# A change to a kernel

A Trainium2 kernel in raw Bass. Each change is traced through the code before it is run; then its result is given, and at the end why.

## The inputs

From the reference program:

~~~python
kernel_name = 'mk_xattn_ffn_d1_seqx_r8_e41e6f'
_drawn_inputs = setup_inputs
def setup_inputs(seed: int=0):
    np.random.seed(seed)
    _w = jnp.asarray
    def _rec_inputs():
        import jax
        import jax.numpy as jnp
        _rk = jax.random.key(seed)
        x = 7.22e-05 + 1 * jax.random.normal(jax.random.fold_in(_rk, 1), (32, 64, 256), jnp.float32)
        _lenS = 64 - jax.random.randint(jax.random.fold_in(_rk, 7), (32,), 0, max(1, 64 // 4) + 1, jnp.int32)
        _lenS2 = 64 - jax.random.randint(jax.random.fold_in(_rk, 8), (32,), 0, max(1, 64 // 4) + 1, jnp.int32)
        _ctx_2048P = jax.random.normal(jax.random.fold_in(_rk, 11), (32, 16, 256), jnp.float32)
        _ctx_2048c = jax.random.dirichlet(jax.random.fold_in(_rk, 511), 0.3 * jnp.ones((16,), jnp.float32), (32, 64))
        _ctx_2048t = jnp.einsum('bsk,bkd->bsd', _ctx_2048c, _ctx_2048P)
        _ctx_2048t = _ctx_2048t * jax.lax.rsqrt(jnp.mean(jnp.square(_ctx_2048t)) + 1e-12) * 0.953939
        ctx_2048 = 4.13588e-05 + 0.999923 * (_ctx_2048t + 0.3 * jax.random.normal(jax.random.fold_in(_rk, 611), (32, 64, 256), jnp.float32))
        return (x, ctx_2048)
    x, ctx_2048 = _rec_inputs()
    def _L0_xattn_setup():
        import jax, jax.numpy as jnp
        import numpy as np
        N_HEAD = 8
        key = jax.random.key(seed)
        k1, k2, k3 = jax.random.split(key, 3)
        b, d, m = (4, 128, 256)
        c, n = (128, 256)
        q = jax.random.normal(k1, (b, d, m), dtype=jnp.float32)
        k = jax.random.normal(k2, (d // d * b, d, n), dtype=jnp.float32).reshape(b, d, n)
        v = jax.random.normal(k3, (b, c, n), dtype=jnp.float32)
        return {'q': q, 'k': k, 'v': v}
    _L0_xattn_all = _L0_xattn_setup()
    _L0_xattn_in = {k: v for k, v in _L0_xattn_all.items() if k in ()}
    del _L0_xattn_all
    def _L0_ffn_setup():
        import jax, jax.numpy as jnp
        import numpy as np
        NUM_EXPERTS = 8
        TOP_K = 2
        EMB = 256
        MLP = 512
        B, S = (4, 128)
        key = jax.random.key(seed)
        ks = jax.random.split(key, 5)
        scale_x = 1.0
        return {'x': jax.random.normal(ks[0], (B, S, EMB), dtype=jnp.float32), 'gate_kernel': jax.random.normal(ks[1], (EMB, NUM_EXPERTS), dtype=jnp.float32) / np.sqrt(EMB), 'w0_kernel': jax.random.normal(ks[2], (NUM_EXPERTS, EMB, MLP), dtype=jnp.float32) / np.sqrt(EMB), 'w1_kernel': jax.random.normal(ks[3], (NUM_EXPERTS, EMB, MLP), dtype=jnp.float32) / np.sqrt(EMB), 'wo_kernel': jax.random.normal(ks[4], (NUM_EXPERTS, MLP, EMB), dtype=jnp.float32) / np.sqrt(MLP)}
    _L0_ffn_all = _L0_ffn_setup()
    _L0_ffn_in = {k: v for k, v in _L0_ffn_all.items() if k in ('gate_kernel', 'w0_kernel', 'w1_kernel', 'wo_kernel')}
    del _L0_ffn_all
    return {'x': x, 'ctx_2048': ctx_2048, 'L0_ffn_gate_kernel': _L0_ffn_in['gate_kernel'], 'L0_ffn_w0_kernel': _L0_ffn_in['w0_kernel'], 'L0_ffn_w1_kernel': _L0_ffn_in['w1_kernel'], 'L0_ffn_wo_kernel': _L0_ffn_in['wo_kernel']}
def setup_inputs(seed=0):
    import zlib
    import numpy as np
    out = dict(_drawn_inputs(seed))
    spreads = {}
    factors = {}
    for name, (base, spread) in spreads.items():
        noise = np.random.default_rng([zlib.crc32(name.encode()), seed]).standard_normal(out[name].shape)
        drawn = base * np.exp(spread * noise) if base else spread * noise
        out[name] = jnp.asarray(drawn.astype(out[name].dtype))
    for name, factor in factors.items():
        out[name] = (out[name] * factor).astype(out[name].dtype)
    return out
~~~

## The kernel

This version passes the check below. Parts that the changes do not touch are left out, as marked.

~~~python
import concourse.bass as bass
from concourse import mybir
from contextlib import ExitStack
def xattn_ffn_kernel(nc, x, ctx_in, gate_w, w0, w1, wo, out):
    f32 = mybir.dt.float32
    f16 = mybir.dt.float16
    bf16 = mybir.dt.bfloat16
    i32 = mybir.dt.int32
    u32 = mybir.dt.uint32
    ALU = mybir.AluOpType
    ACT = mybir.ActivationFunctionType
    AX = mybir.AxisListType
    P = 128
    B, S, M = x.shape
    HD = 8
    T = B * S // P
    ST = T // 2
    G = P // HD
    PAIRS = G // 2
# ... lines 20 to 23 left out
    MXP = 2
# ... lines 25 to 27 left out
    LEAD = 16
    TURN = 2
    STEPS = T * PAIRS
    PTN = 8
# ... lines 32 to 35 left out
    E, _, F = w0.shape
    TOPK = 2
    KC, FC = M // P, F // P
    NT = B * S * TOPK // P + E - 1
    PAY = 3
    WSCALE = 2.0 ** 12
    W_LOADS = 3 * E
    UNITS = ST + 1
    unit_tiles = [(2 * m, 2 * m + 1) for m in range(ST - 2)] + [(T - 2,), (T - 4, T - 3), (T - 1,)]
    rows_at = {(2 * m + 5, 6): m for m in range(ST - 3)}
    logits_at = {(2 * m + 6, 0): m for m in range(ST - 3)}
    rows_at[T - 1, 1] = ST - 3
    logits_at[T - 1, 4] = ST - 3
# ... lines 49 to 55 stand in the diff
    for i in range(-LEAD, STEPS):
        t, p = i // PAIRS, i % PAIRS
# ... lines 58 to 72 left out
    with ctx:
        def sb(name, shape, dt=f32):
            return ctx.enter_context(nc.sbuf_tensor(name, shape, dt))
        def sem(name):
            return ctx.enter_context(nc.semaphore(name))
        def tile_of(a, t):
            rows = a.rearrange("b r m -> (b r) m")[P * t:P * t + P]
            return rows.rearrange("(p hd) m -> hd p m", p=PAIRS)
# ... lines 81 to 86 left out
        ROW0 = 1
# ... lines 88 to 90 left out
        q_sb = sb("q_sb", [P, T, M])
# ... lines 92 to 112 left out
        Q = [sb(f"Q{i}", [P, PAIRS, 2, M], f16) for i in range(3)]
        K = [sb(f"K{i}", [P, PAIRS, 2, M], bf16) for i in range(3)]
# ... lines 115 to 118 left out
        pt = sb("pt", [P, PTN, 2, M])
# ... lines 120 to 131 left out
        iota_t = sb("iota_t", [P, NT], f16)
        token1 = sb("token1", [P, T], f16)
        spare = sb("spare", [P, T, E], f16)
        spare_own = sb("spare_own", [P, E], f16)
        spare_any = sb("spare_any", [E, 1], f16)
        spare_diag = sb("spare_diag", [E, E], f16)
        spare_of = sb("spare_of", [P, E])
        expert_c = sb("expert_c", [P, NT])
# ... lines 140 to 150 stand in the diff
        norm = sb("norm", [P, T])
        wts = sb("wts", [P, TOPK, T])
        pay = sb("pay", [P, PAY, TOPK, T], f16)
        counts = res.rearrange("p u m -> p (u m)").rearrange("p (a t e) -> p a t e", a=4, t=T)
        A, cnt, before_t = counts[:, 0:TOPK], counts[:, 2], counts[:, 3]
        last = Q[2].rearrange("p j u m -> p (j u m)").bitcast(f32).rearrange("p (a u m) -> p a u m", a=4, u=2)
# ... lines 157 to 168 left out
        slot_f = sb("slot_f", [P, 2, TOPK, T])
        past_end = num.rearrange("p u m -> p (u m)")[:, 0:NT * E].rearrange("p (i e) -> p i e", e=E)
        expert_f = sb("expert_f", [P, NT])
        expert_of = sb("expert_of", [P, NT], i32)
        tok = sb("tok", [P, NT])
        empty = sb("empty", [P, NT])
        row_of = sb("row_of", [P, NT])
        wlow = sb("wlow", [P, NT])
# ... lines 177 to 184 stand in the diff
        told = rest[:, n_oh:(1 + PAY) * n_oh].rearrange("p (c k t i) -> p c k t i", c=PAY, k=TOPK, t=T)
        inter = [pt[:, i].rearrange("p u m -> p (u m)") for i in range(2)]
        sil = [pt[:, 2 + i].rearrange("p u m -> p (u m)") for i in range(2)]
        interT = [pt[:, 4 + i].rearrange("p u m -> p (u m)") for i in range(2)]
        xT = [pt[:, 6, i] for i in range(2)]
        gx = [pt[:, 7, i] for i in range(2)]
        y_sb = [rb[:, i] for i in range(2)]
        max_ps = [ctx.enter_context(nc.psum_tensor(f"max_ps{i}", [P, 2, 2, M], f32)) for i in range(2)]
        ring_ps = [ctx.enter_context(nc.psum_tensor(f"ring_ps{i}", [P, 2, M], f32)) for i in range(EXPS)]
        pv_ps = ctx.enter_context(nc.psum_tensor("pv_ps", [P, 2, M], f32))
        y_ps = [pv_ps, ring_ps[2]]
        x_in = [sem(f"x_in{i}") for i in range(ST)]
# ... lines 197 to 207 left out
        nbias_done = sem("nbias_done")
# ... lines 209 to 222 left out
        ring_read = sem("ring_read")
# ... lines 224 to 239 left out
        x2g_out = sem("x2g_out")
        rowl_out = sem("rowl_out")
# ... lines 242 to 250 stand in the diff
        zero_out = sem("zero_out")
        ln2 = sem("ln2")
# ... lines 253 to 256 left out
        top_chain = sem("top_chain")
        top_done = sem("top_done")
        gap_done = sem("gap_done")
        tables = sem("tables")
        norm_in = sem("norm_in")
        norm_done = sem("norm_done")
# ... lines 263 to 265 left out
        chain = sem("chain")
# ... lines 267 to 270 left out
        gidx_done = sem("gidx_done")
# ... lines 272 to 280 left out
        y_full = sem("y_full")
# ... lines 282 to 287 left out
        def bank(key):
            return ring_ps[slots[key] % EXPS]
# ... lines 290 to 316 left out
        def _(sp):
            def store_stack(g, k_too=True):
                if g >= 3:
                    sp.wait_ge(qk_in[g % 3], g // 3 * 64)
                for img, part, split in ((k_img, kpart, k_split), (q_img, qpart, q_split))[not k_too:]:
                    sp.wait_ge(split, g + 1)
                    for h in range(2):
                        half = slice(64 * h, 64 * h + 64)
                        for a in range(QPARTS):
                            r = 64 * h + HR // 2 * a
                            dst = img[g % 3, r:r + HR // 2].rearrange("(b d) (p n) -> (d p) b n", d=HD, p=PAIRS)
                            if img is k_img:
                                src = part[half].rearrange("r b u m -> r b (u m)")
                            else:
                                src = part[half, a:a + 1].rearrange("r o u m -> r o (u m)").broadcast_to([64, KPARTS, 2 * M])
                            sp.dma_start(dst, src).then_inc(stack_out, 16)
# ... lines 333 to 349 left out
            def store_rows(m):
                sp.wait_ge(ln2_done, m + 1)
                sp.dma_start(xrow_rows[m], normed[:, :, :]).then_inc(row_out, 16)
# ... lines 353 to 386 left out
            def load_rb(s):
                sp.wait_ge(rd_out, (s + 1) * 16)
                if s > 0:
                    sp.wait_ge(x2_done, s)
                sp.dma_start(rb.rearrange("p u m -> p (u m)"),
# ... lines 392 to 397 stand in the diff
            sp.dma_start(xrow[ROW0 - 1:ROW0, :], zero[0:1, :]).then_inc(zero_out, 16)
# ... lines 399 to 409 stand in the diff
                if par == 0:
# ... lines 411 to 414 left out
                        load_qk(s + 2)
# ... lines 416 to 434 stand in the diff
            sp.wait_ge(x2g_out, 16)
            sp.wait_ge(x2l_out, 32)
            sp.wait_ge(y_out, NT * 16)
        @block.gpsimd
        def _(g):
# ... lines 440 to 458 left out
            def split_q(s):
                q = q_sb[:, 2 * s:2 * s + 2, :]
                g.wait_ge(qna_done, 2 * s)
                g.tensor_copy(qpart[:, 0], q).then_inc(q_chain, 1)
                g.wait_ge(q_chain, s + 1)
                g.tensor_tensor(qpart[:, 1], q, qpart[:, 0], ALU.subtract).then_inc(q_split, 1)
# ... lines 465 to 474 left out
            def residual_norm(s):
# ... lines 476 to 481 left out
                for u in range(2):
                    last = g.tensor_scalar(normed[:, u, :], x2[:, u, :], mv2[:, u, 0:1], rstd2[:, u:u + 1],
                                           ALU.subtract, ALU.mult)
                last.then_inc(ln2_done, 1)
            def rsqrt(a, b, n):
                g.wait_ge(veps_done, n)
                g.tensor_tensor(rstd[:, a:b], veps[:, a:b], mhalf[:, a:b], ALU.pow).then_inc(rstd_done, 1)
            rsqrt(0, 2, 1)
            split_k(0)
            rsqrt(2, 4, 2)
            rsqrt(4, 6, 3)
            g.wait_ge(consts, 2)
            for q in range(4):
                o = HD * SLOT_OF_Q[q]
# ... lines 496 to 505 stand in the diff
            g.wait_ge(pool_fill, 4)
            g.affine_select(out=tri[:, :], in_=tri[:, :], compare_op=ALU.is_gt, fill=0.0,
                            base=0, pattern=[[1, P]], channel_multiplier=-1).then_inc(tables, 1)
            for dst, pattern, first, step in ((iota_e, [[1, E]], 0, 0), (iota_s, [[1, P]], 0, 0), (iota_t, [[P, NT]], 0, 0),
# ... lines 510 to 513 left out
            for q in range(4):
# ... lines 515 to 517 left out
                g.tensor_copy(unperm[:, 1, to].rearrange("r (j d) -> r j d", d=HD),
                              by_j[:, :, o + HD:o + HD + 1].broadcast_to([P, 4, HD])).then_inc(unperm_fill, 1)
# ... lines 520 to 522 left out
            def load_w0(e):
                g.dma_start(w0_sb[:, KC * e:KC * e + KC, :], w0_view[:, KC * e:KC * e + KC, :]).then_inc(w_in, 16)
# ... lines 525 to 527 left out
            def load_wo(e):
                if e < E // 2:
                    g.wait_ge(k_split, ST)
                    for m in range(ST):
                        g.wait_ge(ring_read, slots["v", m] + 1)
                g.dma_start(wo_sb[:, FC * e:FC * e + FC, :], wo_view[:, FC * e:FC * e + FC, :]).then_inc(w_in, 16)
            for m in (3, 4):
                split_k(m)
                split_q(m)
# ... lines 537 to 562 stand in the diff
            rsqrt_last(2, 3, 1)
# ... lines 564 to 569 left out
            for e in range(4):
# ... lines 571 to 582 stand in the diff
                    g.wait_ge(x_turned, sl.t - 1)
                g.sem_inc(pool_waited, 1)
                g.indirect_dma_start(gx[sl.par], None, xrow, bass.IndirectOffsetOnAxis(ap=gidx[sl.par][:, 0:1], axis=0)
                                     ).then_inc(gx_in[sl.par], 16)
            def scatter(sl):
# ... lines 588 to 590 left out
                g.indirect_dma_start(xacc, bass.IndirectOffsetOnAxis(ap=sidx[sl.par][:, 0:1], axis=0), y_sb[sl.par],
                                     None, compute_op=ALU.add).then_inc(y_out, 16)
# ... lines 593 to 607 left out
        def _(a):
            def evac_v(g):
# ... lines 610 to 615 left out
                a.activation(second, ps[:, :, 16:32].rearrange("p b (v d) -> p b v d", d=HD),
                             ACT.Copy).then_inc(ring_read, 1)
            def evac_max(t):
# ... lines 619 to 622 left out
                a.activation(mrow[:, t % 2, :], bank(("max", t))[0:2 * MXP * PAIRS, 0, 0:M // 2].bitcast(f16),
                             ACT.Copy).then_inc(ring_read, 1)
            def evac_rows(m):
                w = len(unit_tiles[m]) * M
                a.wait_ge(ring_full, slots["rows", m] + 1)
# ... lines 628 to 638 stand in the diff
                    a.wait_ge(pv_full, 2 * (i // 2 - 2) + 2)
                a.wait_ge(ring_full, slots[key] + 1)
                a.activation(pt[:, (2 * i + h) % PTN, :, :], bank(key)[:, :, :], ACT.Exp, scale=SCALE).then_inc(ring_read, 1)
            def evac_pv(t):
# ... lines 643 to 645 left out
                a.activation(pvs[:, :, t % 2, :], pv_ps[:, :, :], ACT.Copy).then_inc(pv_read, 1)
            def normalise(t):
                a.activation(q_sb[:, t, :], q_sb[:, t, :], ACT.Identity, bias=nbias[:, t:t + 1],
                             scale=rstd[:, t:t + 1]).then_inc(qna_done, 1)
            for t in range(6):
                a.dma_start(c_sb[:, t, :], tile_of(ctx_in, t)).then_inc(c_in[t // 2], 16)
# ... lines 652 to 655 left out
            for k in range(3):
                a.dma_start(K[k][IMG:IMG + MXP].rearrange("r p u m -> r (p u m)"), kc[0:16, :]).then_inc(kc_in, 16)
# ... lines 658 to 663 left out
            a.wait_ge(nbias_done, 1)
            for t in range(2, 4):
                normalise(t)
            a.wait_ge(nbias_done, 2)
            for t in range(4, 6):
                normalise(t)
# ... lines 670 to 675 stand in the diff
            evac_max(0)
            for i in range(STEPS):
# ... lines 678 to 682 left out
                if p == TURN and t + 1 < T:
# ... lines 684 to 692 stand in the diff
                    evac_logits(logits_at[t, p])
            evac_pv(T - 1)
# ... lines 695 to 701 stand in the diff
                if sl.has(-2):
                    a.wait_ge(h1_full, sl.t - 1)
                a.activation(xT[sl.par], ring_ps[1][:, 0, :], ACT.Copy).then_inc(xT_done, 1)
            def evac_inter(sl):
# ... lines 706 to 708 left out
                a.activation(interT[sl.par], flat(ring_ps[0]), ACT.Copy).then_inc(interT_done, 1)
# ... lines 710 to 722 left out
        def _(v):
            ln_count = [0]
            def ln1_stats(a, b):
                for t in range(a, b):
                    if t % 2 == 0:
                        v.wait_ge(x_in[t // 2], 32)
                    v.bn_stats(stats[:, t, :], q_sb[:, t, :]).then_inc(ln, 1)
                ln_count[0] += b - a
                v.wait_ge(ln, ln_count[0])
                for t in range(a, b):
                    v.bn_aggr(mv[:, t, :], stats[:, t, :]).then_inc(ln, 1)
                ln_count[0] += b - a
                v.wait_ge(ln, ln_count[0])
                v.tensor_scalar(veps[:, a:b], mv[:, a:b, 1], EPS, None, ALU.add).then_inc(veps_done, 1)
            def ln1_bias(a, b, n):
                v.wait_ge(rstd_done, n)
                v.scalar_tensor_tensor(nbias[:, a:b], mv[:, a:b, 0], -1.0, rstd[:, a:b],
                                       op0=ALU.mult, op1=ALU.mult).then_inc(nbias_done, 1)
# ... lines 741 to 748 left out
            for t in range(2):
                v.tensor_scalar(q_sb[:, t, :], q_sb[:, t, :], mv[:, t, 0:1], rstd[:, t:t + 1],
                                ALU.subtract, ALU.mult).then_inc(qn_done, 1)
            v.wait_ge(qn_done, 2)
            v.tensor_copy(qpart[:, 0], q_sb[:, 0:2, :]).then_inc(q_chain, 1)
            v.wait_ge(q_chain, 1)
            v.tensor_tensor(qpart[:, 1], q_sb[:, 0:2, :], qpart[:, 0], ALU.subtract).then_inc(q_split, 1)
            ln1_stats(2, 4)
            v.memset(pv_ps[:, :, :], 0.0).then_inc(pv_fill, 1)
# ... lines 758 to 763 stand in the diff
                v.tensor_reduce(mx[:, t % 2, :, :, p].rearrange("q mt h -> q h mt"), max_ps[n % 2][:, :, :, :],
                                axis=AX.X, op=ALU.max).then_inc(max_read, 1)
            def parts(t):
# ... lines 767 to 770 left out
                v.tensor_scalar(mp[:, b, :, :, 0, :], mx[:, b, :, :, :], -1.0 / MXSCALE, None,
                                ALU.mult).then_inc(mp_chain, 1)
                v.wait_ge(mp_chain, t + 1)
                v.scalar_tensor_tensor(mp[:, b, :, :, 1, :], mx[:, b, :, :, :], -1.0 / MXSCALE, mp[:, b, :, :, 0, :],
                                       op0=ALU.mult, op1=ALU.subtract).then_inc(mp_done, 1)
            def rows_stats(m):
# ... lines 777 to 782 left out
                for u in range(2):
# ... lines 784 to 802 stand in the diff
                    v.wait_ge(rd_out, s * 16)
                v.reciprocal(rd[:, :], den[:, :]).then_inc(rd_done, 1)
            for i in range(-LEAD, STEPS - LEAD):
                t, p = i // PAIRS, i % PAIRS
                n = i + LEAD
# ... lines 808 to 830 stand in the diff
                then(v.tensor_tensor(cnt[:, a:a + n], A[:, 0, a:a + n], A[:, 1, a:a + n], ALU.add))
                for t in tiles:
                    at = tile_order.index(t)
                    if at + 1 < T:
                        then(v.tensor_tensor(before_t[:, tile_order[at + 1]], before_t[:, t], cnt[:, t], ALU.add))
                    else:
                        v.tensor_tensor(rowcount[:, :], before_t[:, t], cnt[:, t], ALU.add).then_inc(count_done, 1)
            def residual_last(u):
# ... lines 839 to 843 left out
                v.tensor_tensor(x2_last[:, u, :], inv_last[:, u, :], x_last[:, u, :], ALU.add).then_inc(x2l_done, 1)
                v.wait_ge(x2l_done, u + 1)
            def stats_last(x, a):
# ... lines 847 to 851 left out
                v.tensor_scalar(veps3[:, a:a + n], mv3[:, a:a + n, 1], EPS, None, ALU.add).then_inc(veps3_done, 1)
# ... lines 853 to 862 left out
            for k in range(TOPK):
                then(v.tensor_copy(pay[:, 0, k, :], token1[:, :]))
# ... lines 865 to 877 stand in the diff
            v.tensor_tensor(x2, num[:, :, :], xn[:, :, :], ALU.add).then_inc(x2_done, 1)
# ... lines 879 to 883 left out
            v.wait_ge(ring_full, slots["rows", ST - 3] + 1)
# ... lines 885 to 897 stand in the diff
                                        token1[:, :, None].broadcast_to([P, T, E]), op0=ALU.is_equal, op1=ALU.mult))
            v.tensor_reduce(spare_own[:, :], spare.rearrange("p t e -> p e t"), axis=AX.X, op=ALU.max).then_inc(spare_done, 1)
            v.wait_ge(ranks_full, 1)
            before, total = y_ps[1][:, 0, 0:E], y_ps[1][:, 0, E:2 * E]
            then(v.tensor_scalar(tiles_i[:, 0], total, float(P - 1), None, ALU.add))
# ... lines 903 to 913 left out
            then(v.tensor_tensor(A[:, :, :, :], A[:, :, :, :], before_t[:, None, :, :].broadcast_to([P, TOPK, T, E]), ALU.mult))
            then(v.tensor_reduce(slot[:, :, :], A[:, :, :, :], axis=AX.X, op=ALU.add))
            then(v.tensor_copy(slot_i[:, 0], slot[:, :, :]))
            then(v.tensor_scalar(slot_i[:, 1], slot_i[:, 0], P - 1, None, ALU.bitwise_and))
            then(v.tensor_tensor(slot_f[:, 1], slot[:, :, :], slot_i[:, 1], ALU.subtract))
# ... lines 919 to 940 stand in the diff
                                    ALU.is_equal).then_inc(told_done, 1)
            v.wait_ge(spare_turned, 1)
            then(v.tensor_reduce(spare_any[:, :], ring_ps[0][0:E, 0, 0:P // 2].bitcast(f16), axis=AX.X, op=ALU.max))
# ... lines 944 to 965 stand in the diff
                v.tensor_scalar(gidx[sl.par][:, :], tok[:, bass.ds(sl.t, 1)], float(ROW0 - 1), None,
                                ALU.add).then_inc(gidx_done, 1)
            v.wait_ge(slots_done, 1)
            then(v.tensor_tensor(spare_of[:, :], spare_of[:, :], spare_own[:, :], ALU.add))
# ... lines 970 to 978 left out
            def experts(sl):
                if sl.has(2):
                    next_gather(sl.at(2))
                if sl.has(0):
                    v.wait_ge(sil_done, sl.t + 1)
                    v.wait_ge(h1_full, sl.t + 1)
# ... lines 985 to 990 stand in the diff
                    if sl.has(-3):
                        v.wait_ge(y_out, (done.t - 1) * 16)
                    v.tensor_copy(sidx[done.par][:, :], row_of[:, bass.ds(done.t, 1)])
                    v.tensor_scalar(y_sb[done.par], y_ps[done.par][:, 0, :], wslot[:, bass.ds(done.t, 1)], None,
                                    ALU.mult).then_inc(y_done, 1)
            run_slots(v, experts)
        @block.tensor
        def _(pe):
            def scores_max(n):
# ... lines 1000 to 1005 left out
                for mt in range(2):
                    for h in range(2):
                        r = 64 * h
                        last = nc.tensor.matmul(max_ps[n % 2][:, h, mt, :],
# ... lines 1010 to 1016 left out
            def make_v(g):
# ... lines 1018 to 1022 left out
                for u in range(2):
                    for nt in range(2):
                        i = 2 * u + nt
                        last = nc.tensor.matmul(ps[:, i * P:(i + 1) * P], lhsT=c_sb[:, 2 * g + u, nt * P:(nt + 1) * P],
                                                rhs=perm[:, :], start=True, stop=True)
                last.then_inc(ring_full, 1)
            def turn_max(t):
                free_ring(("max", t))
                pe.wait_ge(mp_done, t + 1)
                for mt in range(2):
                    last = nc.tensor.transpose(bank(("max", t))[0:2 * MXP * PAIRS, 0, 64 * mt:64 * mt + 64].bitcast(f16),
                                               mp[:, t % 2, mt].rearrange("p h r j -> p (h r j)"), identh[:, :])
                last.then_inc(ring_full, 1)
            def turn_rows(m):
# ... lines 1037 to 1044 left out
                for u in range(n):
                    for k in range(KC):
                        last = nc.tensor.transpose(bank(("rows", m))[:, u, k * P:(k + 1) * P], rows_of[:, u, k * P:(k + 1) * P],
                                                   ident[:, :])
                last.then_inc(ring_full, 1)
            def unpermute(u):
# ... lines 1051 to 1054 left out
                for which, to in ((1, 1), (0, 0)):
                    for f, a, b in ((0, 0, 96), (1, 96, P)):
                        last = nc.tensor.matmul(max_ps[u][a:b, to, 0, :], lhsT=unperm[:, which, a:b], rhs=pvs[:, f, u, :],
# ... lines 1058 to 1066 left out
                        last = nc.tensor.matmul(bank(("logits", m))[:, u, 0:E], lhsT=gT[:, 2 * u + k, :], rhs=gate_sb[:, k, :],
                                                start=(k == 0), stop=(k == KC - 1))
                last.then_inc(ring_full, 1)
            def scores_exp(i):
# ... lines 1071 to 1077 left out
                for nt in range(2):
                    for h in range(2):
                        r = 64 * h
                        last = nc.tensor.matmul(bank(("exp", i, h))[:, nt, :],
# ... lines 1082 to 1085 left out
            def pv(t, q, nt):
# ... lines 1087 to 1090 left out
                for j in range(4):
                    lhsT = vblock(t, nt, j, q)
                    rows = WINDOW[q][1] - WINDOW[q][0]
                    last = nc.tensor.matmul(pv_ps[32 * j:32 * j + rows, q // 3, :], lhsT=lhsT,
# ... lines 1095 to 1129 left out
            pe.wait_ge(ring_read, slots["logits", UNITS - 1] + 1)
# ... lines 1131 to 1136 left out
            nc.tensor.transpose(ring_ps[0][0:E, 0, 0:P // 2].bitcast(f16), spare_own[:, :], identh[:, :]).then_inc(spare_turned, 1)
            for k in range(TOPK):
# ... lines 1139 to 1149 stand in the diff
            nc.tensor.matmul(y_ps[1][:, 0, 2 * E:3 * E], lhsT=ones[0:E, :], rhs=spare_diag[:, :],
                             start=True, stop=True).then_inc(slots_full, 1)
            def turn_x(sl):
# ... lines 1153 to 1155 left out
                for k in range(KC):
                    last = nc.tensor.transpose(ring_ps[1][:, 0, k * P:(k + 1) * P], gx[sl.par][:, k * P:(k + 1) * P],
                                               ident[:, :])
                last.then_inc(x_turned, 1)
            def turn_inter(sl):
# ... lines 1161 to 1163 left out
                for k in range(FC):
# ... lines 1165 to 1170 stand in the diff
                return w[:, bass.ds(e * n + k, 1), :].rearrange("p o m -> p (o m)")
            def hidden(sl, e):
# ... lines 1173 to 1175 left out
                for w, bank_of, full in ((w0_sb, 0, h0_full), (w1_sb, 1, h1_full)):
                    for k in range(KC):
                        last = nc.tensor.matmul(flat(max_ps[sl.par][:, bank_of]), lhsT=xT[sl.par][:, k * P:(k + 1) * P],
                                                rhs=weight(w, e, KC, k), start=(k == 0), stop=(k == KC - 1))
# ... lines 1180 to 1185 stand in the diff
                    last = nc.tensor.matmul(y_ps[sl.par][:, 0, :], lhsT=interT[sl.par][:, k * P:(k + 1) * P],
                                            rhs=weight(wo_sb, e, FC, k), start=(k == 0), stop=(k == FC - 1))
                last.then_inc(y_full, 1)
# ... lines 1189 to 1191 left out
            def experts(sl):
# ... lines 1193 to 1195 left out
                    turn_inter(sl.at(-1))
                if sl.has(0):
# ... lines 1198 to 1203 stand in the diff
def kernel(**inputs):
    import numpy as _np
# ... lines 1206 to 1220 left out
~~~

## The check

Each version is built for the chip and then run in the instruction-level simulator with its race detector on. The run must end, and the outputs must be finite and agree with the reference within bounds. A version can fail by a data race, a semaphore race, a deadlock, NaN or inf, wrong values, a read of memory that it has not written, or a refusal by the build. The simulator fills memory that was never written with NaN and refuses most reads of bytes that still belong to an earlier tile. The race detector takes semaphore waits and drains, with what follows from them, as order. Queue order serves between TensorE's matmuls and transposes, except in the row-tile case below; on another engine it does not order a compute instruction's write after an earlier compute instruction's read, whatever the distance. It also counts as data races, when nothing orders them, two engines on one PSUM bank and 32-partition quadrant, reads included; two matmuls from different row tiles of one tiling mode into one bank and quadrant; and two Pool instructions in which different Q7 cores both read or both write the same 16 partitions, the cores being counted from each operand's start partition. A wait on an engine's compute instruction covers its earlier compute instructions. Most reads of SBUF or PSUM bytes last written under another tensor's name are refused, padding included.

## Change 1, to the kernel above

~~~diff
--- before.py
+++ after.py
@@ -49,7 +49,6 @@
     V_EARLY = 3
     v_at = {(2 * g - 4, 5): g for g in range(V_EARLY, ST)}
     tile_order = [t for tiles in unit_tiles for t in tiles]
-    top_before = [2 * sum(len(tiles) for tiles in unit_tiles[:n]) for n in range(UNITS)]
     slots = {}
     for g in range(V_EARLY):
         slots["v", g] = len(slots)
@@ -140,11 +139,11 @@
         pad_of = sb("pad_of", [P, NT])
         veps2 = sb("veps2", [P, 2])
         rstd2 = sb("rstd2", [P, 2])
-        lgs = sb("lgs", [P, 2, E])
-        top = sb("top", [P, 2, E])
+        lgs = sb("lgs", [P, T, E])
+        top = K[2][:, 0, 0].bitcast(f32).rearrange("p (t e) -> p t e", e=E)
         gT = q_sb[:, 0:2].rearrange("p u (k m) -> p (u k) m", m=P)
         x2 = q_sb[:, 2:4]
-        topi = sb("topi", [P, 2, E], u32)
+        topi = K[2][:, 1, 0].bitcast(u32).rearrange("p (t e) -> p t e", e=E)
         chosen = sb("chosen", [P, TOPK, T])
         gap = sb("gap", [P, T])
         e2 = sb("e2", [P, T])
@@ -177,8 +176,7 @@
         wslot = sb("wslot", [P, NT])
         gidx = [sb(f"gidx{i}", [P, 1], u32) for i in range(2)]
         sidx = [sb(f"sidx{i}", [P, 1], u32) for i in range(2)]
-        half = pt[:, 0:PTN // 2].rearrange("p n u m -> p (n u m)")
-        onehot_s = half.bitcast(f16).rearrange("p (k t s) -> p k t s", k=TOPK, t=T)
+        onehot_s = K[0].rearrange("p j u m -> p (j u m)").bitcast(f16).rearrange("p (k t s) -> p k t s", k=TOPK, t=T)
         rest = q_sb.rearrange("p t m -> p (t m)").bitcast(f16)
         n_oh = TOPK * T * NT
         onehot_t = rest[:, 0:n_oh].rearrange("p (k t i) -> p k t i", k=TOPK, t=T)
@@ -242,9 +240,9 @@
         veps3_done = sem("veps3_done")
         rstd3_done = sem("rstd3_done")
         ln3_done = sem("ln3_done")
-        onehot_done = sem("onehot_done")
-        pay_done = sem("pay_done")
-        pool_told = sem("pool_told")
+        weights_done = sem("weights_done")
+        weights_full = sem("weights_full")
+        weights_read = sem("weights_read")
         w_in = sem("w_in")
         gate_in = sem("gate_in")
         pool_waited = sem("pool_waited")
@@ -392,6 +390,8 @@
                              rden[s][:, None, :].broadcast_to([G, HD, 2 * M])).then_inc(num_in, 16)
             for t in range(6):
                 sp.dma_start(q_sb[:, t, :], tile_of(x, t)).then_inc(x_in[t // 2], 16)
+            for t in range(6, T):
+                sp.dma_start(q_sb[:, t, :], tile_of(x, t)).then_inc(x_in[t // 2], 16)
             store_stack(0, False)
             load_qk(0)
             sp.wait_ge(zero_fill, 1)
@@ -399,11 +399,7 @@
             sp.dma_start(gate_sb[:, :, :], gate_w.rearrange("(k p) e -> p k e", p=P)).then_inc(gate_in, 16)
             store_stack(1)
             load_qk(1)
-            for t in range(6, 10):
-                sp.dma_start(q_sb[:, t, :], tile_of(x, t)).then_inc(x_in[t // 2], 16)
             load_max(0)
-            for t in range(10, T):
-                sp.dma_start(q_sb[:, t, :], tile_of(x, t)).then_inc(x_in[t // 2], 16)
             store_stack(2)
             for t in range(T):
                 s, par = t // 2, t % 2
@@ -416,19 +412,19 @@
                     if t >= 2:
                         load_den(s - 1)
                         load_num(s - 1)
-                    if t == T - 2:
+                    if t == T - 4:
                         sp.wait_ge(ring_full, slots["exp", PAIRS * (T - 4) - 1, 1] + 1)
                         sp.dma_start(x_last, x_rows[ST - 1]).then_inc(xl_in, 16)
                 else:
                     if t + 1 < T:
                         load_max(t + 1)
+                    if s + 3 < ST:
+                        store_stack(s + 3)
+                    if t >= 5:
+                        store_rows(s - 2)
                     if t >= 3:
                         store_rd(s - 1)
                         load_rb(s - 1)
-                    if t >= 5:
-                        store_rows(s - 2)
-                    if s + 3 < ST:
-                        store_stack(s + 3)
             for n in range(ST - 2, UNITS):
                 store_last_rows(n)
             sp.wait_ge(x2_out, (ST - 2) * 16)
@@ -496,10 +492,10 @@
                 g.tensor_copy(perm[:, :].rearrange("r (a h x) -> r a h x", a=2, h=2)[:, :, :, o:o + HD],
                               ident[:, :].rearrange("r (h d b a) -> r b a h d", h=2, d=HD, b=4)[:, q]).then_inc(consts, 1)
             split_k(1)
+            rsqrt(6, T, 4)
             split_q(1)
             split_k(2)
             split_q(2)
-            rsqrt(6, T, 4)
             g.memset(mone[:, :], -1.0).then_inc(tables, 1)
             g.memset(ones[:, :], 1.0).then_inc(tables, 1)
             g.memset(tri[:, :], 1.0).then_inc(pool_fill, 1)
@@ -537,26 +533,20 @@
             for m in range(3):
                 residual_sum(m)
                 split_k(m + 5)
+                split_q(m + 5)
                 residual_norm(m)
-                split_q(m + 5)
             residual_sum(3)
-            load_w0(0)
-            load_w0(1)
             residual_norm(3)
-            load_w0(2)
-            load_w0(3)
             residual_sum(4)
-            load_w0(4)
-            load_w0(5)
+            for e in range(4):
+                load_w0(e)
             residual_norm(4)
-            load_w0(6)
-            load_w0(7)
+            for e in range(4, E):
+                load_w0(e)
+            for e in range(4, E):
+                load_wo(e)
             residual_sum(5)
-            load_wo(4)
-            load_wo(5)
             residual_norm(5)
-            load_wo(6)
-            load_wo(7)
             def rsqrt_last(a, b, n):
                 g.wait_ge(veps3_done, n)
                 g.tensor_tensor(rstd3[:, a:b], veps3[:, a:b], mhalf[:, a:b], ALU.pow).then_inc(rstd3_done, 1)
@@ -571,12 +561,6 @@
                 load_wo(e)
             g.wait_ge(norm_in, 1)
             g.tensor_tensor(norm[:, :], norm[:, :], mone[:, :], ALU.pow).then_inc(norm_done, 1)
-            g.wait_ge(onehot_done, 1)
-            for c in range(PAY):
-                if c == 1:
-                    g.wait_ge(pay_done, 1)
-                g.tensor_tensor(told[:, c, 1], onehot_t[:, 1], pay[:, c, 1, :, None].broadcast_to([P, T, NT]),
-                                ALU.mult).then_inc(pool_told, 1)
             def gather(sl):
                 g.wait_ge(gidx_done, sl.t + 1)
                 if sl.has(-2):
@@ -628,11 +612,9 @@
                 a.activation(gT.rearrange("p k t -> p (k t)")[:, 0:w], flat(bank(("rows", m)))[:, 0:w],
                              ACT.Copy).then_inc(ring_read, 1)
             def evac_logits(m):
+                a0, n = unit_tiles[m][0], len(unit_tiles[m])
                 a.wait_ge(ring_full, slots["logits", m] + 1)
-                if m > 0:
-                    a.wait_ge(top_done, m)
-                n = len(unit_tiles[m])
-                a.activation(lgs[:, 0:n, :], bank(("logits", m))[:, 0:n, 0:E], ACT.Copy).then_inc(ring_read, 1)
+                a.activation(lgs[:, a0:a0 + n, :], bank(("logits", m))[:, 0:n, 0:E], ACT.Copy).then_inc(ring_read, 1)
             def exp(i, h):
                 key = ("exp", i, h)
                 if h == 0 and i % 2 == 0 and i >= 4:
@@ -670,6 +652,9 @@
             a.wait_ge(v_fill, 4)
             for m in range(V_EARLY):
                 evac_v(m)
+            a.wait_ge(nbias_done, 3)
+            for t in range(6, T):
+                normalise(t)
             a.wait_ge(qk_in[0], 64)
             for t in range(6, T):
                 a.dma_start(c_sb[:, t, :], tile_of(ctx_in, t)).then_inc(c_in[t // 2], 16)
@@ -684,9 +669,6 @@
                     evac_max(t + 1)
                 if (t, p) in v_at:
                     evac_v(v_at[t, p])
-                if 3 <= i < 3 + T - 6:
-                    a.wait_ge(nbias_done, 3)
-                    normalise(i + 3)
                 if (t, p) in rows_at:
                     evac_rows(rows_at[t, p])
                 if (t, p) in logits_at:
@@ -695,7 +677,7 @@
             for m in range(ST - 2, UNITS):
                 evac_rows(m)
                 evac_logits(m)
-            a.wait_ge(gap_done, UNITS)
+            a.wait_ge(gap_done, 5)
             a.activation(e2[:, :], gap[:, :], ACT.Exp).then_inc(e2_done, 1)
             def evac_x(sl):
                 a.wait_ge(x_turned, sl.t + 1)
@@ -758,6 +740,8 @@
             ln1_bias(2, 4, 2)
             ln1_stats(4, 6)
             ln1_bias(4, 6, 3)
+            ln1_stats(6, T)
+            ln1_bias(6, T, 4)
             def reduce(n):
                 t, p = n // PAIRS, n % PAIRS
                 v.wait_ge(max_full, n + 1)
@@ -784,19 +768,20 @@
                     v.bn_aggr(mv2[:, u, :], stats2[:, u, :]).then_inc(ln2, 1)
                 v.wait_ge(ln2, m * 4 + 4)
                 v.tensor_scalar(veps2[:, :], mv2[:, 0:2, 1], EPS, None, ALU.add).then_inc(veps2_done, 1)
-            def choose(m):
-                tiles = unit_tiles[m]
-                n = len(tiles)
+            tops = [0]
+            def choose(m, tiles):
+                a0, a1 = tiles[0], tiles[-1] + 1
                 v.wait_ge(ring_read, slots["logits", m] + 1)
-                for u in range(n):
-                    v.max(top[:, u, :], lgs[:, u, :]).then_inc(top_chain, 1)
-                v.wait_ge(top_chain, top_before[m] + n)
-                v.tensor_tensor(gap[:, tiles[0]:tiles[0] + n], top[:, 0:n, 1], top[:, 0:n, 0], ALU.subtract).then_inc(gap_done, 1)
-                for u in range(n):
-                    v.max_index(topi[:, u, :], top[:, u, :], lgs[:, u, :]).then_inc(top_chain, 1)
-                v.wait_ge(top_chain, top_before[m] + 2 * n)
-                v.tensor_copy(chosen[:, :, tiles[0]:tiles[0] + n],
-                              topi[:, 0:n, 0:TOPK].rearrange("p u k -> p k u")).then_inc(top_done, 1)
+                for t in tiles:
+                    v.max(top[:, t, :], lgs[:, t, :]).then_inc(top_chain, 1)
+                tops[0] += len(tiles)
+                v.wait_ge(top_chain, tops[0])
+                v.tensor_tensor(gap[:, a0:a1], top[:, a0:a1, 1], top[:, a0:a1, 0], ALU.subtract).then_inc(gap_done, 1)
+                for t in tiles:
+                    v.max_index(topi[:, t, :], top[:, t, :], lgs[:, t, :]).then_inc(top_chain, 1)
+                tops[0] += len(tiles)
+                v.wait_ge(top_chain, tops[0])
+                v.tensor_copy(chosen[:, :, a0:a1], topi[:, a0:a1, 0:TOPK].rearrange("p u k -> p k u")).then_inc(top_done, 1)
             def recip(s):
                 v.wait_ge(den_in, (s + 1) * 64)
                 if s > 0:
@@ -808,23 +793,17 @@
                 reduce(n)
                 if n % PAIRS == PAIRS - 1:
                     parts(n // PAIRS)
-                if n == LEAD:
-                    ln1_stats(6, T)
-                if n == LEAD + 2:
-                    ln1_bias(6, T, 4)
-                if t >= 3 and t % 2 == 1 and p == 2:
+                if t >= 3 and t % 2 == 1 and p == 6:
                     recip((t - 3) // 2)
-                if t >= 4 and t % 2 == 0 and p == 4:
+                if t >= 4 and t % 2 == 0 and p == 7:
                     rows_stats((t - 4) // 2)
-                if t >= 6 and t % 2 == 0 and p == 2:
-                    choose((t - 6) // 2)
             links = [0]
             def then(op):
                 links[0] += 1
                 op.then_inc(chain, 1)
                 v.wait_ge(chain, links[0])
             def count(m, tiles):
-                v.wait_ge(top_done, m + 1)
+                v.wait_ge(top_done, m)
                 a, n = tiles[0], len(tiles)
                 then(v.tensor_tensor(A[:, :, a:a + n], chosen[:, :, a:a + n, None].broadcast_to([P, TOPK, n, E]),
                                      iota_e[:, None, None, :].broadcast_to([P, TOPK, n, E]), ALU.is_equal))
@@ -865,13 +844,13 @@
             lead_e = E // 2
             for i in range(2):
                 then(v.memset(ends[i][:, 0:lead_e], 0.0))
-            choose(ST - 4)
-            count(ST - 4, range(T - 6))
+            choose(ST - 5, range(T - 8))
+            count(1, range(T - 8))
             recip(ST - 2)
             residual_last(0)
             stats_last([x2_last[:, 0, :]], 2)
-            choose(ST - 3)
-            count(ST - 3, unit_tiles[ST - 3])
+            choose(ST - 3, range(T - 8, T - 4))
+            count(2, range(T - 8, T - 4))
             v.wait_ge(num_in, (ST - 1) * 96)
             then(v.tensor_tensor(num[:, :, :], num[:, :, :], rb[:, :, :], ALU.mult))
             v.wait_ge(x2_out, (ST - 2) * 16)
@@ -885,13 +864,13 @@
             norm_last([normed[:, u, :] for u in range(2)], x2_pair, 0, 2)
             residual_last(1)
             stats_last([x2_last[:, 1, :]], 3)
-            choose(ST - 2)
+            choose(ST - 2, unit_tiles[ST - 2])
             norm_last([normed_last[:, 1, :]], [x2_last[:, 1, :]], 3, 3)
-            count(ST - 2, unit_tiles[ST - 2])
-            choose(ST - 1)
-            count(ST - 1, unit_tiles[ST - 1])
-            choose(ST)
-            count(ST, unit_tiles[ST])
+            count(3, unit_tiles[ST - 2])
+            choose(ST - 1, unit_tiles[ST - 1])
+            count(4, unit_tiles[ST - 1])
+            choose(ST, unit_tiles[ST])
+            count(5, unit_tiles[ST])
             v.wait_ge(e2_done, 1)
             v.tensor_scalar(norm[:, :], e2[:, :], 1.0, None, ALU.add).then_inc(norm_in, 1)
             then(v.scalar_tensor_tensor(spare[:, :, :], cnt[:, :, :], 0.0,
@@ -919,22 +898,13 @@
             v.wait_ge(x2g_out, 16)
             v.wait_ge(pv_full, T * 8)
             then(v.tensor_copy(slot_f[:, 0], slot_i[:, 1]))
-            def where(k):
-                return v.tensor_tensor(onehot_t[:, k], slot_f[:, 1, k, :, None].broadcast_to([P, T, NT]),
-                                       iota_t[:, None, :].broadcast_to([P, T, NT]), ALU.is_equal)
-            def tell(c):
-                then(v.tensor_tensor(told[:, c, 0], onehot_t[:, 0], pay[:, c, 0, :, None].broadcast_to([P, T, NT]), ALU.mult))
-            where(1).then_inc(onehot_done, 1)
-            v.wait_ge(norm_done, 1)
-            then(v.tensor_scalar(wts[:, 0, :], norm[:, :], WSCALE, None, ALU.mult))
-            then(v.tensor_tensor(wts[:, 1, :], wts[:, 0, :], e2[:, :], ALU.mult))
-            then(v.tensor_copy(pay[:, 1], wts[:, :, :]))
-            v.tensor_tensor(pay[:, 2], wts[:, :, :], pay[:, 1], ALU.subtract).then_inc(pay_done, 1)
-            then(where(0))
-            tell(0)
-            v.wait_ge(pay_done, 1)
-            tell(1)
-            tell(2)
+            for k in range(TOPK):
+                then(v.tensor_tensor(onehot_t[:, k], slot_f[:, 1, k, :, None].broadcast_to([P, T, NT]),
+                                     iota_t[:, None, :].broadcast_to([P, T, NT]), ALU.is_equal))
+            def tell(c, k):
+                return v.tensor_tensor(told[:, c, k], onehot_t[:, k], pay[:, c, k, :, None].broadcast_to([P, T, NT]), ALU.mult)
+            for k in range(TOPK):
+                then(tell(0, k))
             for k in range(TOPK):
                 for t in range(T):
                     v.tensor_scalar(onehot_s[:, k, t, :], iota_s[:, :], slot_f[:, 0, k, t:t + 1], None,
@@ -944,22 +914,26 @@
             v.tensor_tensor(spare_diag[:, :], identh[0:E, 0:E], spare_any[:, 0:1].broadcast_to([E, E]),
                             ALU.mult).then_inc(diag_done, 1)
             v.wait_ge(told_full, 1)
-            told_ps = pv_ps.rearrange("p u m -> p (u m)")[:, 0:PAY * NT].rearrange("p (c i) -> p c i", c=PAY)
             for i in range(2):
-                v.tensor_scalar(gidx[i][:, :], told_ps[:, 0, i:i + 1], float(ROW0 - 1), None, ALU.add).then_inc(gidx_done, 1)
-            then(v.tensor_copy(tok[:, :], told_ps[:, 0, :]))
+                v.tensor_scalar(gidx[i][:, :], pv_ps[:, 0, i:i + 1], float(ROW0 - 1), None, ALU.add).then_inc(gidx_done, 1)
+            then(v.tensor_copy(tok[:, :], pv_ps[:, 0, 0:NT]))
             then(v.tensor_tensor(past_end[:, :, :], iota_t[:, :, None].broadcast_to([P, NT, E]),
                                  ends[end][:, None, lead_e:].broadcast_to([P, NT, E]), ALU.is_ge))
             then(v.tensor_reduce(expert_f[:, :], past_end[:, :, :], axis=AX.X, op=ALU.add))
             then(v.tensor_scalar(expert_of[:, :], expert_f[:, :], float(E - 1), None, ALU.min))
-            then(v.tensor_copy(wlow[:, :], told_ps[:, 2, :]))
-            then(v.scalar_tensor_tensor(wslot[:, :], told_ps[:, 1, :], 1.0, wlow[:, :], op0=ALU.mult, op1=ALU.add))
-            then(v.tensor_scalar(wslot[:, :], wslot[:, :], 1.0 / WSCALE, None, ALU.mult))
             v.wait_ge(slots_full, 1)
             spare_ps = y_ps[1][:, 0, 2 * E:3 * E]
             v.wait_ge(spare_done, 1)
             v.scalar_tensor_tensor(spare_of[:, :], spare_own[:, :], 0.0, spare_ps, op0=ALU.is_equal,
                                    op1=ALU.mult).then_inc(slots_done, 1)
+            v.wait_ge(norm_done, 1)
+            then(v.tensor_scalar(wts[:, 0, :], norm[:, :], WSCALE, None, ALU.mult))
+            then(v.tensor_tensor(wts[:, 1, :], wts[:, 0, :], e2[:, :], ALU.mult))
+            then(v.tensor_copy(pay[:, 1], wts[:, :, :]))
+            then(v.tensor_tensor(pay[:, 2], wts[:, :, :], pay[:, 1], ALU.subtract))
+            for k in range(TOPK):
+                for c in range(1, PAY):
+                    tell(c, k).then_inc(weights_done, 1)
             def next_gather(sl):
                 if sl.has(-2):
                     v.wait_ge(gx_in[sl.par], (sl.upto - 1) * 16)
@@ -985,6 +959,13 @@
                     if sl.has(-2):
                         v.wait_ge(inter_turned, sl.t - 1)
                     v.tensor_tensor(inter[sl.par], sil[sl.par], flat(max_ps[sl.par][:, 1]), ALU.mult).then_inc(inter_done, 1)
+                if sl.peeled and sl.t == 1:
+                    v.wait_ge(weights_full, 1)
+                    then(v.tensor_copy(wlow[:, :], y_ps[1][:, 1, NT:2 * NT]))
+                    v.scalar_tensor_tensor(wslot[:, :], y_ps[1][:, 1, 0:NT], 1.0, wlow[:, :], op0=ALU.mult,
+                                           op1=ALU.add).then_inc(weights_read, 1)
+                    v.wait_ge(weights_read, 1)
+                    then(v.tensor_scalar(wslot[:, :], wslot[:, :], 1.0 / WSCALE, None, ALU.mult))
                 if sl.has(-1):
                     done = sl.at(-1)
                     v.wait_ge(y_full, done.t + 1)
@@ -1139,11 +1120,7 @@
                 for t in range(T):
                     n = k * T + t
                     pe.wait_ge(told_done, n + 1)
-                    if n == T:
-                        pe.wait_ge(pool_told, PAY)
-                    last = nc.tensor.matmul(pv_ps.rearrange("p u m -> p (u m)")[:, 0:PAY * NT]
-                                            .rearrange("p (c i) -> p c i", c=PAY),
-                                            lhsT=onehot_s[:, k, t, :], rhs=told[:, :, k, t, :],
+                    last = nc.tensor.matmul(pv_ps[:, 0, 0:NT], lhsT=onehot_s[:, k, t, :], rhs=told[:, 0, k, t, :],
                                             start=(n == 0), stop=(n == TOPK * T - 1))
             last.then_inc(told_full, 1)
             pe.wait_ge(diag_done, 1)
@@ -1165,6 +1142,15 @@
                     last = nc.tensor.transpose(flat(ring_ps[0])[:, k * P:(k + 1) * P], inter[sl.par][:, k * P:(k + 1) * P],
                                                ident[:, :])
                 last.then_inc(inter_turned, 1)
+            def slot_weights():
+                pe.wait_ge(weights_done, TOPK * (PAY - 1))
+                for k in range(TOPK):
+                    for t in range(T):
+                        n = k * T + t
+                        last = nc.tensor.matmul(y_ps[1][:, 1, 0:(PAY - 1) * NT].rearrange("p (c i) -> p c i", c=PAY - 1),
+                                                lhsT=onehot_s[:, k, t, :], rhs=told[:, 1:PAY, k, t, :],
+                                                start=(n == 0), stop=(n == TOPK * T - 1))
+                last.then_inc(weights_full, 1)
             def expert(sl):
                 return pe.value_load(expert_of[0:1, bass.ds(sl.t, 1)])
             def weight(w, e, n, k):
@@ -1180,6 +1166,8 @@
                     last.then_inc(full, 1)
             def output(sl, e):
                 pe.wait_ge(interT_done, sl.t + 1)
+                if sl.peeled and sl.t == 1:
+                    pe.wait_ge(weights_read, 1)
                 if sl.has(-2):
                     pe.wait_ge(y_done, sl.t - 1)
                 for k in range(FC):
@@ -1198,6 +1186,8 @@
                     hidden(sl, e)
                 if sl.has(1):
                     turn_x(sl.at(1))
+                if sl.peeled and sl.t == 0:
+                    slot_weights()
                 if sl.has(-1):
                     output(sl.at(-1), e_before)
             run_slots(pe, experts)
~~~

### Trace

1. Hunks in order.
 - `top_before` goes.
 - `lgs` grows to [P,16,8]. `top` and `topi` become views of `K[2]`, and `onehot_s` becomes a view of `K[0]`.
 - Semaphores `weights_done/full/read` replace `onehot_done`, `pay_done`, `pool_told`.
 - SP: x tiles 6..15 load early, `x_last` loads at t=12, and the odd-t order is stack, rows, rd, rb.
 - Pool: `rsqrt(6,T,4)` comes earlier, `split_q` precedes `residual_norm`, weight loads are regrouped, and the told products go.
 - Scalar: logits go to their own tiles, normalise 6..15 comes early, and `gap_done` is waited to 5.
 - Vector: ln1 for 6..15 moves ahead of the loop, recip moves to p 6 and row stats to p 7, and there are five `choose`/`count` calls. The weight columns are told late.
 - PE: the told group is column 0 only, with new `slot_weights` in `y_ps[1][:,1]` and a `weights_read` wait.

2. Shapes. T=16, ST=8, PAIRS=8, E=8, NT=32+7=39, UNITS=9. `K[2][:,0,0]` holds 256 bf16, which is 128 fp32 = T*E. `topi` is the same with u32. `K[0]` flattened holds 8·2·256=4096 two-byte elements and `onehot_s` needs 2·16·128=4096. `told` ends at 4·1248=4992 of 8192 f16. `lgs` adds 448 bytes and `top`/`topi` give back 128, so growth is small.

3. Is `K[2]` free when `v.max(top[:, t, :], ...)` first writes? `K[g%3]` serves stacks 2 and 5, so tile 11 is its last reader. The calls stand after the loop whose last `reduce` waits `max_full` 128. The scores of tile 11 end at PE step 95, while max 127 runs LEAD=16 steps ahead, about step 111. `choose(3)` also waits for logits 3, evacuated at (12,0). Reads and writes use the same tensor name. Tile 11 is over by then.

4. `K[0]`: stack 6 (tiles 12, 13) is last. `v.wait_ge(pv_full, T * 8)` stands before the one-hot writes, so every score matmul is covered.

5. Counts of `choose`: units 3 (tiles 0–7), 5 (8–11), 6 (14), 7 (12,13), 8 (15). That gives `top_done` 5 and `gap_done` 5. `count(1..5)` waits 1..5. `tops` runs 8,16,20,24,25,26,28,30,31,32, each equal to the increments so far. Logits 3 implies 0..2 on the scalar queue. Tile order 0..11,14,12,13,15 matches the `before_t` chain.

6. `choose(3)` waits for less than the old `choose(4)`, and `count` then writes `A` inside `res`. Could Pool still use `res`? `rows_stats(5)` must precede vector's write of `x2` for stack 6. It is not among the printed lines from `lead_e` to that write, so it stands above, in lines left out. The inputs of its statistics come from `residual_sum(5)`. No printed line shows a conflict.

7. Removed wait `top_done` in `evac_logits`: it guarded reuse of the two `lgs` rows. Now `a0:a0+n` is distinct for each unit (0,2,..,10,14,12,15), so nothing is overwritten.

8. Early norms. `veps_done` reaches 4 after `ln1_stats(6, T)`. `rsqrt(6, T, 4)` waits 4 and gives `rstd_done` 4, and `ln1_bias(6, T, 4)` raises `nbias_done` to 3, which the scalar waits for. Can it cycle? Pool reaches it after `split_k(1)`, which needs context tiles 2 and 3, issued first by the scalar, and stack 0 stored. `split_q(1)` wants `qna_done` 2 from normalise 2 and 3, ahead on the scalar queue. Context tiles 6+ are issued later, but `split_k(3)` is later on Pool too. The x loads have no wait. `split_k(1)`'s own waits are left out; nothing printed makes them depend on `nbias_done` 3.

9. `split_q(s)` has only a `qna_done` wait before overwriting `qpart`. Its protection from stack s-1's store must come through `split_k(s)` before it, whose lines are left out. That order holds everywhere: 1, 2, 3, 4 and m+5.

10. SP order, middle trip t=5 (s=2). `store_stack(5)` needs split 5, which stands after `residual_sum(0)`, fed by `load_rb(0)` at t=3. `store_rows(0)` then needs `ln2_done` 1, from vector row stats at (4,7), and `store_rd(1)` needs recip(1) at (5,6). Vector at (5,6) needs PE max step 62 for tile 7, stack 3, loaded at t=2. No later SP entry is involved.
 Last, t=15: `store_rows(5)` precedes `store_rd(6)`. It needs `ln2_done` 6 from `rows_stats(5)`, which needs `load_rb(5)` of t=13. `recip(6)` stands after `choose(3)` and needs `load_den(6)` of t=14. No cycle.

11. `x_last` at t=12 waits for exp 95 half 1, the last score of tile 11. `Q[2]` has no later stack, so the DMA is ordered, and PE reaches that point with max rows 11 only.

12. Column 0: `then(tell(0, k))` completes before the one-hots, and `told_done` covers it for PE. `pv_ps[:, 0, 0:NT]` is read for `gidx` and `tok`. `output(0)` rewrites `pv_ps` only after `interT_done` 1, which follows `inter_done` 1, later on vector than those reads.

13. Weight columns: `pay[:,1]` and `pay[:,2]` are completed by `then`. Four `tell` increments match `TOPK * (PAY - 1)` = 4. The output is 78 columns at `y_ps[1][:,1]`, in the one 2 KiB bank of `ring_ps[2]`. Does the start flag hurt `before`, `total` or `spare_ps`? The Trainium skill's PSUM page says the first matmul of a group clears bits and not data. Besides, vector's read of `spare_ps` precedes its `weights_done` increments, so there is no collision either.

14. Vector at slot 1 waits `weights_full`. PE gives it at slot 0 after `hidden` and `turn_x(1)`, neither needing vector's slot 1. `wslot` is complete before the first `y_sb` multiply, which follows in the same step. Each of the two reads takes one PSUM tensor.

15. `output(1)` overwrites that bank. `interT_done` 2 alone would not suffice, since `inter_done` 2 stands before the weight reads. The guard is `if sl.peeled and sl.t == 1: pe.wait_ge(weights_read, 1)`, traced in step 2 through `sl.at(-1)`. Is step 2 peeled? `run_slots` is left out, but vector's `sl.has(-3)` is a build-time test, so a loop body with it true likely does not start before 3. Steps 0..2 are then likely separate, and the guard is emitted if `at` keeps the flag.

16. While `slot_weights` runs, slot 0 writes `pt` (sil, inter), and `onehot_s` is no longer there. `told` in `q_sb` has no expert-phase writer printed. `then` is used only in the peeled step, so its static counts hold.

17. The riskiest access is vector's read of `y_ps[1][:,1]` beside `output(1)`, closed by the `weights_read` wait. The hidden parts, `run_slots` and the users of `res`, leave some doubt. Printed lines give no fault, so the version is expected to pass.

Verdict before the run: it passes the check (chance of passing: 83 in 100).

### Result

The version passed the check. It also gave the right result on a Trainium2 chip.

## Why change 1 passed

A near version failed with a data race:

~~~text
PsumBankConflict: PSUM bank conflict (core 0): DVE READ(pv_ps) and the earlier PE WRITE(pv_ps) both use PSUM bank 7, partitions 0-31, and nothing orders them: the earlier instruction is PE instruction #1762 and engine DVE is only synchronized with PE instructions through #1756.
Prior Instruction I-4972 :  PE Matmult out=[dt.float32@pv_ps_set:[[512, 128], [1, 256]]] in=[dt.float32@wo_sb_set:R[PE_tmp_4970][[8192, 128], [1, 256]], dt.float32@pt_set+2432:[[4096, 128], [1, 128]]] start_tensor_calc=False stop_tensor_calc=True tile_size=(128, 128) tile_position=(0, 0)  update:S[y_full]++1
[cut]
~~~

From that version to this one:

~~~diff
--- before.py
+++ after.py
@@ -243,4 +243,5 @@
         weights_done = sem("weights_done")
         weights_full = sem("weights_full")
+        weights_read = sem("weights_read")
         w_in = sem("w_in")
         gate_in = sem("gate_in")
@@ -961,6 +962,8 @@
                 if sl.peeled and sl.t == 1:
                     v.wait_ge(weights_full, 1)
-                    then(v.tensor_copy(wlow[:, :], pv_ps[:, 1, NT:2 * NT]))
-                    then(v.scalar_tensor_tensor(wslot[:, :], pv_ps[:, 1, 0:NT], 1.0, wlow[:, :], op0=ALU.mult, op1=ALU.add))
+                    then(v.tensor_copy(wlow[:, :], y_ps[1][:, 1, NT:2 * NT]))
+                    v.scalar_tensor_tensor(wslot[:, :], y_ps[1][:, 1, 0:NT], 1.0, wlow[:, :], op0=ALU.mult,
+                                           op1=ALU.add).then_inc(weights_read, 1)
+                    v.wait_ge(weights_read, 1)
                     then(v.tensor_scalar(wslot[:, :], wslot[:, :], 1.0 / WSCALE, None, ALU.mult))
                 if sl.has(-1):
@@ -1145,5 +1148,5 @@
                     for t in range(T):
                         n = k * T + t
-                        last = nc.tensor.matmul(pv_ps[:, 1, 0:(PAY - 1) * NT].rearrange("p (c i) -> p c i", c=PAY - 1),
+                        last = nc.tensor.matmul(y_ps[1][:, 1, 0:(PAY - 1) * NT].rearrange("p (c i) -> p c i", c=PAY - 1),
                                                 lhsT=onehot_s[:, k, t, :], rhs=told[:, 1:PAY, k, t, :],
                                                 start=(n == 0), stop=(n == TOPK * T - 1))
@@ -1164,4 +1167,6 @@
             def output(sl, e):
                 pe.wait_ge(interT_done, sl.t + 1)
+                if sl.peeled and sl.t == 1:
+                    pe.wait_ge(weights_read, 1)
                 if sl.has(-2):
                     pe.wait_ge(y_done, sl.t - 1)
~~~

The easiest place to break was the new PSUM group for the slot weights. `slot_weights` writes 78 columns of `y_ps[1][:, 1, ...]`, which lie in the single 2 KiB bank of `ring_ps[2]`. `output` for slot 1 writes `y_ps[1][:, 0, :]` in that bank. Vector reads the weights after raising its second `inter_done`, so `interT_done` does not order those reads before `output`. `pe.wait_ge(weights_read, 1)` does, because the last PSUM read carries `.then_inc(weights_read, 1)`.

The near version kept the weights in `pv_ps[:, 1, ...]`, which is the bank of `y_ps[0]`, and had no `weights_read`. Vector read it at slot 1 while PE ran `output` for slot 0. Vector's newest PE wait there is `h1_full` 2. After that matmul come `turn_x` for slot 2 (2 transposes) and `output` for slot 0 (4 matmuls), which is the message's gap from #1756 to #1762. The write named carries `update:S[y_full]++1`.

The bank and quadrant rule comes from the message, and the Trainium skill's PSUM page agrees: different columns of one bank still collide. In the passing version slot 0's output uses the other bank, and slot 1's waits.

The trace in hindsight. The forecast was right. Steps 14 and 15 decided it: `weights_full` orders the group before vector's reads, and `weights_read` orders those reads before the next write to the bank. Step 12 rightly leaves `pv_ps` to column 0, whose reads end before slot 0's output. The recounted values hold: 4096 elements of `onehot_s`, 4992 of 8192 for `told`, `tops` up to 32, five `top_done`, four `weights_done`. Steps 6, 8 and 9 rest partly on left-out lines (`rows_stats(5)`, the waits of `split_k`), and steps 15 and 16 infer the peeling in `run_slots`. The pass settles those doubts for the checker. The chip run gave the right result, but does not prove each order.

To carry over. When a late accumulation group is put into a PSUM tensor that a pipelined loop also writes, find every matmul into that 2 KiB bank, other columns included, and check that a wait orders the group's last read before the next such write.
